# Graph network with batch norm, then gated multi-head attention with residual norm

A Trainium2 kernel in Tile, and a series of changes to it. Each change is traced through the code, then its result is given.

The kernel aggregates node features over a normalised adjacency, applies a two-layer MLP with batch norm, and then runs four-head attention with a graph-gated query and layer norms, over 16 batches of 1024 tokens and 256 channels. In `fast`, work is queued by `put` into slots, eight per batch; each pass of the `t` loop issues two slots of pieces and then four attention steps made of `scores`, `exps`, `sums` and `attend`. PE does the products into PSUM tiles, ScalarE the exponentials and affine steps, VectorE and GpSimd the sums and norms, and several transposes go through DRAM tiles and 32×32 VectorE blocks. The code order is the issue order under `manual_schedule`; semaphores come from each tile's recorded reads and writes, and tiles of one tag share a fixed number of slots. `values_load` returns a flag on the denominators' range; `general` holds a softmax with its maximum.

## The inputs

The reference program's inputs, by name, type and shape:

~~~text
x: float32 [16, 1024, 256]
adj: float32 [1024, 1024]
L0_gnn_W1: float32 [512, 256]
L0_gnn_b1: float32 [512]
L0_gnn_g1: float32 [512]
L0_gnn_be1: float32 [512]
L0_gnn_W2: float32 [256, 512]
L0_gnn_b2: float32 [256]
L0_gnn_g2: float32 [256]
L0_gnn_be2: float32 [256]
L1_gnn_para: float32 [1, 256, 32, 32]
L1_gnn_kv_w: float32 [256, 512]
~~~

## The kernel

This version passes the check below. Parts that the changes do not touch are left out, as marked.

~~~python
from contextlib import ExitStack
import concourse.bass as bass
import concourse.tile as tile
from concourse import mybir
from concourse.bass import ts
from concourse.masks import make_identity
from concourse._compat import with_exitstack
F32 = mybir.dt.float32
AF = mybir.ActivationFunctionType
OP = mybir.AluOpType
AX = mybir.AxisListType
PSUM = bass.MemoryType.PSUM
DRAM = bass.MemoryType.DRAM
P = 128
EPS = 1e-5
HEADS = 4
@with_exitstack
def gnn_norm_attention_kernel(
    ctx: ExitStack,
    tc: tile.TileContext,
    x: bass.AP,
    adj: bass.AP,
# ... lines 23 to 33 left out
):
    nc = tc.nc
    B, N, C = x.shape
    H = W1.shape[0]
    NT = N // P
    CT = C // P
    HT = H // P
    FB = 512
    NH = N // FB
    HD = C // HEADS
    scale = (1.0 + 1e-6) / (HD**0.5 + 1e-6)
    const = ctx.enter_context(tc.tile_pool(name="const", bufs=1))
    dram = ctx.enter_context(tc.tile_pool(name="dram", bufs=1, space=DRAM))
    ctx.enter_context(tc.manual_schedule())
    ident = const.tile([P, P], F32, name="ident")
    make_identity(nc, ident)
    ones = const.tile([P, 1], F32, name="ones")
    nc.vector.memset(ones, 1.0)
    mhalf = const.tile([P, NT], F32, name="mhalf")
    nc.vector.memset(mhalf, -0.5)
    def rsqrt(dst, src, add):
        n = src.shape[1]
        if add:
            nc.gpsimd.tensor_scalar(dst, src, add, None, op0=OP.add)
            src = dst
        nc.gpsimd.tensor_tensor(dst, src, mhalf[:, :n], OP.pow)
    def load_vec(src, n, name):
        t = const.tile([P, n], F32, name=name)
        with nc.allow_non_contiguous_dma(reason="a few hundred numbers"):
            nc.sync.dma_start(t, src.rearrange("(c p) -> p c", p=P))
        return t
    yT_all = dram.tile([B, NT, C, P], F32, name="yT")
    y_chunk = [[yT_all[b][:, ts(c, P), :].rearrange("i p n -> p i n") for c in range(CT)] for b in range(B)]
    Q = 32
    NQ = P // Q
    y_blk = [yT_all[b].rearrange("i (d e) (q n) -> q e (i d) n", e=Q, q=NQ) for b in range(B)]
    DR = 8
    CD = C + HEADS * DR
    o_dram = {(b, h): dram.tile([NT // NH, CD, P], F32, name=f"o{b}_{h}") for b in range(B) for h in range(NH)}
    x1_dram = {
        (b, j): dram.tile([CT, 2 * P, P], F32, name=f"x1_{b}_{j}") for b in range(2, B) for j in range(NT // 2)
    }
    st2_dram = dram.tile([2, C], F32, name="st2_d")
    c_dram = [dram.tile([NT, P], F32, name=f"crow_d{b}") for b in range(B)]
    AR = 4
    LDP = 2
    s2 = const.tile([P, CT], F32, name="s2")
    t2 = const.tile([P, CT], F32, name="t2")
    def seven(product, u, v, out, done=lambda i, j: None):
        nc.scalar.copy(u, product(1))
        yield
        nc.vector.tensor_add(out[0][0], product(2), u)
# ... lines 86 to 102 left out
    with ExitStack() as l0:
        w0 = l0.enter_context(tc.tile_pool(name="w0", bufs=1))
        hp = l0.enter_context(tc.tile_pool(name="hp", bufs=9))
        W1T = w0.tile([P, CT, H], F32, name="W1T")
        W2T = w0.tile([P, HT, C], F32, name="W2T")
        st1 = w0.tile([P, HT, B * NH, 6], F32, name="st1")
        units = [(b, h) for b in range(B) for h in range(NH)]
        KEEP = 4
        h_dram = [dram.tile([P, HT, FB], F32, name=f"h{u}") for u in range(len(units) - KEEP)]
        hT = {}
        st2 = w0.tile([P, CT, B * NH, 6], F32, name="st2")
        aggT = []
        def bn_moments(st, c, name):
            mv = w0.tile([P, 2], F32, name=f"mv_{name}{c}")
            nc.vector.bn_aggr(mv, st[:, c].rearrange("p k s -> p (k s)"))
            rs = w0.tile([P, 1], F32, name=f"rs_{name}{c}")
            rsqrt(rs, mv[:, 1:2], EPS)
            return mv, rs
        def bn_affine(mv, rs, c, g, be, bias, s, t, name):
            col = slice(c, c + 1)
            mu = w0.tile([P, 1], F32, name=f"mu_{name}{c}")
            nc.vector.tensor_add(mu, mv[:, 0:1], bias[:, col])
            nc.vector.tensor_sub(mu, bias[:, col], mu)
            nc.vector.tensor_mul(s[:, col], rs, g[:, col])
            nc.vector.scalar_tensor_tensor(t[:, col], mu, s[:, col], be[:, col], op0=OP.mult, op1=OP.add)
        s1 = w0.tile([P, HT], F32, name="s1")
        t1 = w0.tile([P, HT], F32, name="t1")
        with ExitStack() as ph1:
            ahp = ph1.enter_context(tc.tile_pool(name="ahp", bufs=1))
            xp = ph1.enter_context(tc.tile_pool(name="xp", bufs=2))
            tmp = ph1.enter_context(tc.tile_pool(name="tmp", bufs=1))
            aggp = ph1.enter_context(tc.tile_pool(name="aggp", bufs=2))
            ps = ph1.enter_context(tc.tile_pool(name="ps1", bufs=4, space=PSUM))
            adj_r = adj.rearrange("(c p) m -> p c m", p=P)
            A = []
            for i in range(0, NT, 2):
                t = hp.tile([P, 2, N], F32, tag="h", name=f"A{i}")
# ... lines 140 to 142 left out
            def load_x(b):
                if b < B:
                    xts[b] = xp.tile([P, NT, C], F32, tag="x", name=f"x{b}")
                    nc.sync.dma_start(xts[b], x[b].rearrange("(c p) d -> p c d", p=P))
            wn = xp.tile([P, HT * C + CT * H], F32, tag="x", name="wn")
# ... lines 148 to 155 left out
            AhT = ahp.tile([P, NT, N], F32, name="AhT")
            KB = FB // P
            row = w0.tile([P, NT], F32, name="row")
            col = w0.tile([P, NH, NT], F32, name="col")
            diag = w0.tile([P, NT], F32, name="diag")
            scr = w0.tile([P, P], F32, name="scr")
            junk = aggp.tile([P, CT, N], F32, tag="agg", name="junk")
            for h in range(NH):
# ... lines 164 to 174 left out
                for j in range(NT):
                    p = ps.tile([P, FB], F32, tag="ah"[j % 2], name="pat")
# ... lines 177 to 183 left out
            deg = w0.tile([P, NT], F32, name="deg")
# ... lines 185 to 187 left out
            dinv = w0.tile([P, NT], F32, name="dinv")
            rsqrt(dinv, deg, 0.0)
            def scale_half(h):
                p = ps.tile([P, FB], F32, tag="h", name="pdr")
                for k in range(KB):
                    i = h * KB + k
                    nc.tensor.transpose(p[:, ts(k, P)], dinv[:, i : i + 1].to_broadcast([P, P]), ident)
                for j in range(NT):
                    t = AhT[:, j, ts(h, FB)]
                    nc.vector.scalar_tensor_tensor(t, t, dinv[:, j : j + 1], p, op0=OP.mult, op1=OP.mult)
            for c in range(HT):
                p = ps.tile([P, FB], F32, tag="a", name="pw1")
# ... lines 200 to 202 left out
            for c in range(CT):
                p = ps.tile([P, FB], F32, tag="a", name="pw2")
# ... lines 205 to 209 left out
            KN = NT // 2
            bq = [[AhT[:, i * KN : (i + 1) * KN, ts(h, FB)] for h in range(NH)] for i in range(2)]
            T = ahp.tile([P, 3, KN, FB], F32, name="T")
            t3, t2_, t4 = (T[:, i] for i in range(3))
            sx = {}
            def sums_b():
                nc.vector.tensor_sub(t3, bq[1][1], bq[0][1])
                nc.vector.tensor_sub(bq[0][1], bq[0][1], bq[0][0])
                nc.vector.tensor_sub(t2_, bq[1][1], bq[0][1])
                nc.vector.tensor_sub(t4, bq[1][0], t2_)
            def blocks_x(b):
                return [[xts[b][:, i * KN : (i + 1) * KN, ts(c, P)] for i in range(2)] for c in range(CT)]
            def sums_x(b):
                if b < B:
                    (x00, x01), (x10, x11) = blocks_x(b)
                    t = xp.tile([P, 3, KN, P], F32, tag="s", name=f"sx{b}")
                    nc.gpsimd.tensor_sub(t[:, 0], x00, x10)
                    nc.gpsimd.tensor_add(x10, x10, x11)
                    nc.gpsimd.tensor_sub(t[:, 1], x10, x00)
                    nc.gpsimd.tensor_sub(t[:, 2], x01, t[:, 1])
                    sx[b] = t
            def aggregate(b):
                g = aggp.tile([P, CT, N], F32, tag="agg", name=f"agg{b}")
                aggT.append(g)
                out_q = [[g[:, c, ts(h, FB)] for h in range(NH)] for c in range(CT)]
                if b == 0:
                    for h in range(NH):
                        for c in range(CT):
                            p = ps.tile([P, FB], F32, tag="a", name="pa")
# ... lines 239 to 249 left out
                else:
# ... lines 251 to 254 left out
                    def product(n):
                        p = ps.tile([P, FB], F32, tag="a", name="pa")
                        for k in range(KN):
                            nc.tensor.matmul(p, xs[n][:, k, :], bs[n][:, k, :], start=(k == 0), stop=(k == KN - 1))
                        return p
                    u, v = (tmp.tile([P, FB], F32, tag=n, name=f"{n}{b}") for n in "uv")
                    yield from seven(product, u, v, out_q)
                load_x(b + 2)
            HH = H // 2
            wq = [[W1T[:, j, ts(i, HH)] for j in range(CT)] for i in range(2)]
            SW = w0.tile([P, 4, HH], F32, name="SW")
            def sums_w():
                nc.gpsimd.tensor_add(SW[:, 0], wq[1][0], wq[1][1])
                nc.gpsimd.tensor_sub(SW[:, 1], SW[:, 0], wq[0][0])
                nc.gpsimd.tensor_sub(SW[:, 2], wq[0][0], wq[1][0])
                nc.gpsimd.tensor_sub(SW[:, 3], wq[0][1], SW[:, 1])
            def hidden_blocks(b):
# ... lines 272 to 275 left out
                for u in unit:
                    hT[u] = hp.tile([P, HT, FB], F32, tag="h", name=f"hT{u}")
                nc.gpsimd.tensor_sub(b01, b11, b01)
                def half(f):
                    def product(n):
                        p = ps.tile([P, FB], F32, tag="h", name="ph")
                        nc.tensor.matmul(p, ws[n][:, ts(f, P)], bs[n], start=True, stop=True)
                        return p
                    def done(i, h):
                        nc.vector.bn_stats(st1[:, i * (HT // 2) + f, unit[h], :], out_q[i][h])
                    out_q = [[hT[unit[h]][:, i * (HT // 2) + f, :] for h in range(NH)] for i in range(2)]
                    u, v = (tmp.tile([P, FB], F32, tag=f"{n}{f}", name=f"{n}{f}_{b}") for n in "uv")
                    return seven(product, u, v, out_q, done)
# ... lines 289 to 303 left out
            def hidden(b, h, f):
                p = ps.tile([P, FB], F32, tag="h", name="ph")
                for k in range(CT):
                    nc.tensor.matmul(
                        p,
                        W1T[:, k, ts(f, P)],
                        aggT[b][:, k, ts(h, FB)],
                        start=(k == 0),
                        stop=(k == CT - 1),
                    )
                return p
# ... lines 315 to 324 left out
            for f in range(HT):
                for h in range(NH):
                    u = (B - 1) * NH + h
                    if f == 0:
                        hT[u] = hp.tile([P, HT, FB], F32, tag="h", name=f"hT{u}")
# ... lines 330 to 333 left out
        right = lambda name, bufs: ctx.enter_context(tc.tile_pool(name=name, bufs=bufs, side="right"))
# ... lines 335 to 337 left out
        RD = keep.tile([P, B * NT + 1, HEADS], F32, name="RD")
        ones32 = keep.tile([P, 32], F32, name="ones32")
        stq = keep.tile([P, 2, C // Q], F32, name="stq")
        nc.gpsimd.memset(ones32, 1.0)
        kvw = keep.tile([P, CT, 2 * C], F32, name="kvw")
        para_sb = keep.tile([P, CT, N], F32, name="para_sb")
# ... lines 344 to 346 left out
        def load_adj():
            n = len(adjs)
            if n < B * NT:
                t = adjp.tile([P, N], F32, tag="adj", name=f"adj{n}")
                nc.sync.dma_start(t, adj[ts(n % NT, P), :])
                adjs.append(t)
        def load_weights(k):
            if k == 1:
                nc.sync.dma_start(kvw, kv_w.rearrange("(c p) f -> p c f", p=P))
            if 1 <= k <= AR:
                load_adj()
            if k == NT // 2 + 1:
                nc.sync.dma_start(para_sb, para.rearrange("o (c p) h w -> p c (o h w)", p=P))
        def load(b, j):
            shape = [P, CT, 2 * P] if b == 0 else [P, 2, C]
            yts[b, j] = ldp.tile(shape, F32, tag="yt", name=f"yt{b}_{j}")
            xrs[b, j] = ldp.tile([P, 2, C], F32, tag="xr", name=f"xr{b}_{j}")
            fetch_rows(b, j)
# ... lines 365 to 377 left out
        with ExitStack() as ph2:
            yp = ph2.enter_context(tc.tile_pool(name="yp", bufs=3))
            tmp = ph2.enter_context(tc.tile_pool(name="tmp2", bufs=2))
            ps = ph2.enter_context(tc.tile_pool(name="ps2", bufs=8, space=PSUM, reuse_waits="tile"))
            KF = HT // 2
            wq = [[W2T[:, j * KF : (j + 1) * KF, ts(i, P)] for j in range(2)] for i in range(CT)]
            SV = tmp.tile([P, 4, KF, P], F32, tag="SV", bufs=1, name="SV")
# ... lines 385 to 389 left out
            KB_ = KEEP // NH
            pairs = [list(range(B - KB_, B))] + [[b, b + 1] for b in range(0, B - KB_, 2)]
            def fetch(u):
                hT[u] = hp.tile([P, HT, FB], F32, tag="h", name=f"hL{u}")
                nc.sync.dma_start(hT[u], h_dram[u])
            def first(u, fs=range(HT)):
                for f in fs:
                    nc.scalar.activation(
                        hT[u][:, f, :], hT[u][:, f, :], AF.Relu, bias=t1[:, f : f + 1], scale=s1[:, f : f + 1]
                    )
            mom = {}
            def second(b, lead, final):
# ... lines 402 to 405 left out
                ys = [yp.tile([P, CT, FB], F32, tag="y", bufs=4, name=f"y{u}") for u in unit]
                def product(n):
                    p = ps.tile([P, FB], F32, tag="a", name="po")
                    for k in range(KF):
                        nc.tensor.matmul(p, ws[n][:, k, :], bs[n][:, k, :], start=(k == 0), stop=(k == KF - 1))
                    return p
                def done(c, h):
                    nc.vector.bn_stats(st2[:, c, b * NH + h, :], ys[h][:, c, :])
                    if final and (c, h) in ((1, 1), (0, 1)):
                        mom[c] = bn_moments(st2, c, "bn2")
                    if final and (c, h) == (0, 1):
                        for k in (1, 0):
                            bn_affine(*mom[k], k, g2t, be2t, b2t, s2, t2, "bn2")
                u, v = (tmp.tile([P, FB], F32, tag=n, name=f"{n}2_{b}") for n in "uv")
# ... lines 420 to 441 left out
            for k, pair in enumerate(pairs):
# ... lines 443 to 446 left out
                if not ahead:
                    for j in range(LDP):
                        load(0, j)
                    for j in range(LDP, NT // 2):
                        t = accp.tile([P, 2, FB], F32, tag="acc", name=f"first{j}")
# ... lines 452 to 460 left out
    NP = HEADS // 2
    den_lo, den_hi = 1e-20, 1e30
    def ln_stats(sm, r, name):
        n = r.shape[1]
        mv = sm.tile([P, n, 2], F32, tag="mv", name=f"mv_{name}")
        for a in range(n):
            st = sm.tile([P, 6], F32, tag="st", bufs=2, name=f"st_{name}_{a}")
            nc.vector.bn_stats(st, r[:, a, :])
            nc.vector.bn_aggr(mv[:, a, :], st)
        rs = sm.tile([P, n], F32, tag="rs", name=f"rs_{name}")
        rsqrt(rs, mv[:, :, 1], EPS)
        return mv, rs
    def ln_apply(r, mv, rs):
        nc.vector.tensor_scalar(r, r, mv[:, 0, 0:1], rs, op0=OP.subtract, op1=OP.mult)
    def fast():
      with ExitStack() as fx:
        pool = lambda name, bufs, **k: fx.enter_context(tc.tile_pool(name=name, bufs=bufs, **k))
# ... lines 478 to 493 left out
        def bn2(b, j):
            for c in range(CT):
                t = yts[b, j][:, c, :]
                nc.scalar.activation(t, t, AF.Identity, bias=t2[:, c : c + 1], scale=s2[:, c : c + 1])
        def constants_q():
            with nc.allow_non_contiguous_dma(reason="a few hundred numbers"):
                for k, t in enumerate((s2, t2)):
                    nc.sync.dma_start(st2_dram[k].rearrange("(k p) -> p k", p=P), t)
                for q in range(NQ):
                    nc.sync.dma_start(
                        stq[q * Q : (q + 1) * Q], st2_dram.rearrange("s (d e) -> e s d", e=Q)
                    )
        def bn2_q(b, j):
            y = yts[b, j].rearrange("p a (d n) -> p a d n", n=Q)
            for k, op in enumerate((OP.mult, OP.add)):
                sc = stq[:, k, :].unsqueeze(1).unsqueeze(3).to_broadcast([P, 2, C // Q, Q])
                nc.gpsimd.tensor_tensor(y, y, sc, op)
        def rows(b, j):
            x1s[b, j] = x1p.tile([P, 2, C], F32, tag="x1", name=f"x1_{b}_{j}")
            nc.vector.transpose(x1s[b, j].rearrange("p a c -> p (a c)"), yts[b, j].rearrange("p a c -> p (a c)"))
            nc.vector.tensor_add(x1s[b, j], x1s[b, j], xrs[b, j])
        def begin(b):
            x1Ts[b] = x1Tp.tile([P, CT, N], F32, tag="x1T", name=f"x1T_{b}")
            css[b] = sm.tile([P, NT], F32, tag="cs", bufs=2, name=f"cs_{b}")
        def ln1_a(b, j):
            if b == 0:
                p = ps_t.tile([P, 2, C], F32, tag="t", name="py")
# ... lines 521 to 523 left out
                x1s[b, j] = x1p.tile([P, 2, C], F32, tag="x1", name=f"x1_{b}_{j}")
                nc.vector.tensor_add(x1s[b, j], p, xrs[b, j])
            mv, rs = ln_stats(sm, x1s[b, j], f"a{b}_{j}")
            nm = sm.tile([P, 2], F32, tag="nm", name=f"nm_a{b}_{j}")
# ... lines 528 to 531 left out
            mvs[b, j] = nm, rs
        def ln1_b(b, j):
            nm, rs = mvs.pop((b, j))
            for a in range(2):
                r = x1s[b, j][:, a, :]
                i = 2 * j + a
                nc.scalar.activation(
                    r, r, AF.Identity, bias=nm[:, a : a + 1], scale=rs[:, a : a + 1], accum_out=css[b][:, i : i + 1]
                )
        XB = {}
        def put_x1(b, j):
            for c in range(CT):
                nc.sync.dma_start(
                    x1_dram[b, j][c].rearrange("(a p) f -> p a f", p=P), x1s[b, j][:, :, ts(c, P)]
                )
        def get_x1(b, j):
            t = XB[b, j] = ldp.tile([P, CT * 2 * P], F32, tag="yt", name=f"xb{b}_{j}")
            blk = x1_dram[b, j].rearrange("c (m n) (q f) -> q n (c m) f", n=Q, q=NQ)
            for q in range(NQ):
                nc.sync.dma_start(
                    t[q * Q : (q + 1) * Q].rearrange("p (m f) -> p m f", f=Q), blk[q]
                )
        def x1_v(b, j):
            nc.vector.transpose(x1Ts[b][:, :, ts(j, 2 * P)], XB.pop((b, j)).rearrange("p (c n) -> p c n", c=CT))
        def x1_t(b, j):
            p = ps_t.tile([P, CT, 2 * P], F32, tag="t", name="px")
            for a in range(2):
                for c in range(CT):
                    nc.tensor.transpose(p[:, c, ts(a, P)], x1s[b, j][:, a, ts(c, P)], ident)
            nc.vector.tensor_copy(x1Ts[b][:, :, ts(j, 2 * P)], p)
        def means(b):
            nc.vector.tensor_scalar_mul(css[b], css[b], 1.0 / C)
            hcs[b] = sm.tile([P, NT], F32, tag="hcs", bufs=2, name=f"hcs_{b}")
            nc.vector.tensor_scalar_mul(hcs[b], css[b], 0.5)
        def crow(b):
            crows[b] = crp.tile([P, N], F32, tag="crow", name=f"crow_{b}")
            if b == 0:
                for h in range(NH):
                    p = ps_t.tile([P, FB], F32, tag="t", name="pc")
                    for k in range(FB // P):
                        j = h * (FB // P) + k
                        nc.tensor.transpose(p[:, ts(k, P)], css[b][:, j : j + 1].to_broadcast([P, P]), ident)
                    nc.scalar.copy(crows[b][:, ts(h, FB)], p)
                return
            p = ps_t.tile([P, FB], F32, tag="t", name="pc")
            nc.tensor.transpose(p[:NT, :P], css[b], ident)
            t = crows[b][:NT, :P]
            nc.scalar.copy(t, p[:NT, :P])
            nc.sync.dma_start(c_dram[b], t)
            nc.sync.dma_start(crows[b], c_dram[b].rearrange("j p -> (j p)").partition_broadcast(P))
        SIGNED = 5
        def wg_a(b, i):
            t = wgp.tile([P, N], F32, tag="wg", name=f"wg_{b}_{i}")
            wgs[b, i] = t
            if i < SIGNED:
                nc.scalar.activation(t, crows[b], AF.Tanh, bias=hcs[b][:, i : i + 1], scale=-0.5)
            else:
                nc.scalar.activation(t, crows[b], AF.Abs, bias=css[b][:, i : i + 1], scale=-1.0)
                nc.scalar.activation(t, t, AF.Tanh, scale=-0.5)
        def wg_b(b, i):
            t = wgs[b, i]
            if i < SIGNED:
                ti = t.bitcast(mybir.dt.int32)
                nc.vector.tensor_scalar(ti, ti, -(2**31), None, op0=OP.bitwise_or)
            nc.vector.scalar_tensor_tensor(t, t, 1.0, adjs[b * NT + i], op0=OP.add, op1=OP.mult)
            load_adj()
        def gate(b, i):
            wg_a(b, i)
            for k in range(i - 2, i + 1) if i == NT - 1 else (i - 2,):
                if k >= 0:
                    wg_b(b, k)
        def keys(b, c, h):
            if h == 0:
                kTs[b, c] = kp.tile([P, N], F32, tag="kT", name=f"kT_{b}_{c}")
            p = ps_t.tile([P, FB], F32, tag="t", name="pk")
            for k in range(CT):
                nc.tensor.matmul(
                    p, kvw[:, k, ts(c, P)], x1Ts[b][:, k, ts(h, FB)], start=(k == 0), stop=(k == CT - 1)
                )
            (nc.vector.tensor_copy if b == 0 else nc.scalar.copy)(kTs[b, c][:, ts(h, FB)], p)
        def values(b, j):
            if j == 0:
                vs[b] = vp.tile([P, NT, C], F32, tag="v", name=f"v_{b}")
            p = ps_t.tile([P, FB], F32, tag="t", name="pv")
# ... lines 616 to 625 left out
        def graph(b, m):
            h, c, k = m // (CT * NT), m // NT % CT, m % NT
            if k == 0:
                pg[b] = ps_t.tile([P, FB], F32, tag="t", name="pg")
            nc.tensor.matmul(
                pg[b], x1s[b, k // 2][:, k % 2, ts(c, P)], wgs[b, k][:, ts(h, FB)], start=(k == 0), stop=(k == NT - 1)
            )
            if k == NT - 1:
                queries(b, c, h, pg[b])
        def queries(b, c, h, p):
            qs = qTs[b, c, h] = qp.tile([P, FB], F32, tag="qT", name=f"qT_{b}_{c}_{h}")
            nc.vector.tensor_mul(qs, p, para_sb[:, c, ts(h, FB)])
            nc.vector.tensor_scalar(qs, qs, 0.0, scale, op0=OP.max, op1=OP.mult)
        def step(g):
            b, s = divmod(g, NS)
            hf, pair, cp = s // (NP * NT // 2), s // (NT // 2) % NP, s % (NT // 2)
            return b, hf, pair, cp
        def scores(g):
            b, hf, pair, cp = step(g)
            for a in range(2):
                cb = 2 * cp + a
                t = ps_s.tile([P, 2, FB], F32, tag="s", name=f"s{g}_{a}")
# ... lines 648 to 657 left out
        def exps(g):
            for a in range(2):
                E[g, a] = ep.tile([P, 2, FB], F32, tag="e", name=f"e{g}_{a}")
                nc.scalar.activation(E[g, a], S.pop((g, a)), AF.Exp)
        def sums(g):
            b, hf, pair, cp = step(g)
            if cp == 0:
                ACC[b, hf, pair] = accp.tile([P, 2, FB], F32, tag="acc", name=f"acc{g}")
                nc.vector.tensor_add(ACC[b, hf, pair], E[g, 0], E[g, 1])
            else:
                for a in range(2):
                    nc.vector.tensor_add(ACC[b, hf, pair], ACC[b, hf, pair], E[g, a])
        def by_pe(b, hf):
            return b == B - 1 and hf == NH - 1
        def attend(g):
            b, hf, pair, cp = step(g)
            if cp == 0:
                O[b, hf, pair] = [ps_t.tile([P, FB], F32, tag="t", name=f"o{g}_{r}") for r in range(2)]
            for a in range(2):
                cb = 2 * cp + a
                for r in range(2):
                    for h in range(2):
                        nc.tensor.matmul(
                            O[b, hf, pair][r][h * HD : (h + 1) * HD, :],
                            vs[b][r * HD : (r + 1) * HD, cb, pair * P + h * HD : pair * P + (h + 1) * HD],
                            E[g, a][r * HD : (r + 1) * HD, h, :],
                            start=(cb == 0),
                            stop=(cb == NT - 1),
                        )
                E.pop((g, a))
            if cp == NT // 2 - 1:
                t = otp.tile([P, FB], F32, tag=f"ot{pair}", bufs=1, name=f"ot{g}")
                o = O.pop((b, hf, pair))
                nc.scalar.copy(t, o[0])
                nc.vector.tensor_add(t, o[1], t)
                if by_pe(b, hf):
                    OT[b, hf, pair] = t
                else:
                    put_o(b, hf, slice(pair * P, (pair + 1) * P), t)
        def put_o(b, hf, rows_, t):
            nc.sync.dma_start(
                o_dram[b, hf][:, rows_, :].rearrange("i p n -> p i n"), t.rearrange("p (i n) -> p i n", n=P)
            )
        def dens(b, hf):
            p = ps_t.tile([P, FB], F32, tag="t", name="pd")
            for pair in range(NP):
                acc = ACC.pop((b, hf, pair))
                for h in range(2):
                    k = 32 * (2 * pair + h)
                    nc.tensor.matmul(p[k : k + 32, :], ones32, acc[:, h, :], start=True, stop=True)
            DT[b, hf] = otp.tile([P, FB], F32, tag="dt", bufs=1, name=f"dt{b}_{hf}")
            nc.scalar.copy(DT[b, hf], p)
            if not by_pe(b, hf):
                for k in range(HEADS):
                    put_o(b, hf, slice(C + k * DR, C + (k + 1) * DR), DT[b, hf][32 * k : 32 * k + DR, :])
        R = {}
        KB = FB // P
        def recips(b, hf):
            p = ps_t.tile([P, KB, P], F32, tag="t", name="pr")
            for k in range(KB):
                nc.tensor.transpose(p[:, k, :], DT[b, hf][:, ts(k, P)], ident)
            i = b * NT + hf * KB
            nc.vector.reciprocal(
                RD[:, i : i + KB, :], p.rearrange("p k (h r) -> p k h r", r=32)[:, :, :, 0]
            )
        OB = {}
        def back(b, j):
            hf, k = divmod(2 * j, KB)
            p = OB[b, j] = ps_t.tile([P, 2, C], F32, tag="t", name="pf")
            for a in range(2):
                for pair in range(NP):
                    nc.tensor.transpose(p[:, a, ts(pair, P)], OT[b, hf, pair][:, ts(k + a, P)], ident)
        def fetch_o(b, j):
            hf, k = divmod(2 * j, KB)
            t = OB[b, j] = otp.tile([P, 2, CD], F32, tag="ob", bufs=2, name=f"ob{b}_{j}")
            blk = o_dram[b, hf].rearrange("i (d e) (q n) -> q e (i d) n", e=Q, q=NQ)
            for q in range(NQ):
                nc.sync.dma_start(
                    t[q * Q : (q + 1) * Q].rearrange("p a (d n) -> p (a d) n", n=Q),
                    blk[q][:, ts(k // 2, 2 * CD // Q), :],
                )
        def finish_a(b, j):
            hf, k = divmod(2 * j, KB)
            pool_r = (rp, "r") if b < B - 1 or not by_pe(b, hf) else (x1p, "x1")
            rd = RD[:, b * NT + 2 * j : b * NT + 2 * j + 2, :]
            if by_pe(b, hf):
                r = pool_r[0].tile([P, 2, C], F32, tag=pool_r[1], name=f"r_{b}_{j}")
                p = OB.pop((b, j))
            else:
                t = pool_r[0].tile([P, 2, CD], F32, tag=pool_r[1], name=f"r_{b}_{j}")
                nc.vector.transpose(
                    t.rearrange("p a c -> p (a c)"), OB.pop((b, j)).rearrange("p a c -> p (a c)")
                )
                nc.vector.reciprocal(rd, t[:, :, C:].rearrange("p a (h r) -> p a h r", r=DR)[:, :, :, 0])
                p = r = t[:, :, :C]
            nc.vector.tensor_mul(
                r.rearrange("p a (h d) -> p a h d", h=HEADS),
                p.rearrange("p a (h d) -> p a h d", h=HEADS),
                rd.unsqueeze(3).to_broadcast([P, 2, HEADS, HD]),
            )
            nc.vector.tensor_add(r, r, x1s.pop((b, j)))
            mv, rs = ln_stats(sm, r, f"z{b}_{j}")
            nm = sm.tile([P, 2], F32, tag="nm", name=f"nm_{b}_{j}")
            for a in range(2):
                nc.gpsimd.tensor_scalar(
                    nm[:, a : a + 1], mv[:, a, 0:1], rs[:, a : a + 1], -1.0, op0=OP.mult, op1=OP.mult
                )
            R[b, j] = (r, rs, nm)
        def finish_b(b, j):
            r, rs, nm = R.pop((b, j))
            for a in range(2):
                nc.scalar.activation(
                    r[:, a, :], r[:, a, :], AF.Identity, bias=nm[:, a : a + 1], scale=rs[:, a : a + 1]
                )
            nc.sync.dma_start(out[b, ts(j, 2 * P), :].rearrange("(a p) c -> p a c", p=P), r)
        last = (B - 1) * NT
        def range_so_far():
            flat = RD[:, :last, :].rearrange("p a h -> p (a h)")
            for k, op in enumerate((OP.max, OP.max, OP.min, OP.min)):
                if k % 2 == 0:
                    nc.vector.tensor_reduce(RD[:, B * NT, k : k + 1], flat, AX.X, op)
                else:
                    nc.vector.tensor_copy(RD[:, B * NT, k : k + 1], RD[:, B * NT, k - 1 : k])
        badi = []
        def range_all():
            flat = RD[:, last:, :].rearrange("p a h -> p (a h)")
            mm = sm.tile([P, 4], F32, tag="mm", bufs=1, name="mm")
            nc.vector.tensor_reduce(mm[:, 0:1], flat, AX.X, OP.max)
            nc.vector.tensor_reduce(mm[:, 1:2], flat, AX.X, OP.min)
            nc.vector.tensor_scalar(mm[:, 2:3], mm[:, 0:1], 1.0 / den_lo, None, op0=OP.is_le)
            nc.vector.tensor_scalar(mm[:, 3:4], mm[:, 1:2], 1.0 / den_hi, None, op0=OP.is_ge)
            pf = ps_t.tile([P, FB], F32, tag="t", name="pflag")
            nc.tensor.matmul(pf[:1, :2], ones, mm[:, 2:4], start=True, stop=True)
            bad = sm.tile([1, 2], F32, tag="bad", bufs=1, name="bad")
            nc.vector.tensor_scalar(bad, pf[:1, :2], -1.0, float(P), op0=OP.mult, op1=OP.add)
            badi.append(keep.tile([1, 1], mybir.dt.int32, name="badi"))
            nc.vector.tensor_add(badi[0], bad[:, 0:1], bad[:, 1:2])
        NS = NT // 2 * NP * NH
        NC = NS // 2
        NK = NT // 2
        at, between = {}, {}
        def put(w, t, f, *a):
            at.setdefault(w * NC + t, []).append((f, a))
        WG = (3, 3, 2)
        KV = (2, 3, 3)
        QG = (4, 6, 5, 5, 6, 6)
        for b in range(B):
            for hf in range(NH):
                t = (hf + 1) * (NC // NH)
                put(b, t, dens, b, hf)
                if by_pe(b, hf):
                    put(b, t, recips, b, hf)
                for k in range(KB // 2):
                    j = hf * (KB // 2) + k
                    if b * NH + hf < B * NH - 3:
                        t_f, t_a, t_b = (t + 1, t + 2 + k, t + 6 + k) if hf == 0 else (t + 1, t + 4 + k, t + 6 + k)
                    elif not by_pe(b, hf):
                        t_f, t_a, t_b = t, t + 2 * k, t + 2 + 2 * k if b < B - 1 else (t + 2, NC + 1)[k]
                        if b == B - 1 and k == 0:
                            between[(b * NC + t_b) * 2 + NK // 2] = [(finish_b, (b, j))]
                            t_b = None
                    else:
                        t_f, t_a, t_b = t, t + 1 + k, t + 2 + k
                    put(b, t_f, back if by_pe(b, hf) else fetch_o, b, j)
                    if t_a == t:
                        between[(b * NC + t) * 2 + NK // 2] = [(finish_a, (b, j))]
                    else:
                        put(b, t_a, finish_a, b, j)
                    if t_b is not None:
                        put(b, t_b, finish_b, b, j)
            if b == 0:
                continue
            if b > 1:
                put(b - 2, 2, begin, b)
                for j in range(NT // 2):
                    put(b - 2, j, load, b, j)
                    put(b - 2, j + 1, bn2_q, b, j)
                    put(b - 2, j + 2, rows, b, j)
                    put(b - 2, j + 2, ln1_a, b, j)
                    put(b - 2, j + 3, ln1_b, b, j)
                    put(b - 2, j + 3, put_x1, b, j)
                    put(b - 2, 5 + j // 2 * 2, get_x1, b, j)
                    put(b - 2, min(6 + j, NC), x1_v, b, j)
                put(b - 2, NC - 2, means, b)
                put(b - 2, NC - 1, crow, b)
            i = 0
            for t, n in enumerate(WG):
                for i in range(i, i + n):
                    put(b - 1, t, gate, b, i)
                i += 1
            kv = [(keys, (b, c, h)) for h in range(NH) for c in range(CT)]
# ... lines 849 to 863 left out
        short = (dens, recips, x1_t, back)
        def is_short(fa):
            f, a = fa
            return f in short
        long = (keys, values, graph)
        def spread(few, many):
            res, done = [], 0
            for k, fa in enumerate(few):
                upto = len(many) * (k + 1) // (len(few) + 1)
                res += many[done:upto] + [fa]
                done = upto
            return res + many[done:]
        def arrange(pieces):
            first = []
            gates = [fa for fa in pieces if fa[0] is gate]
            many = [fa for fa in pieces if fa[0] in long]
            first += [fa for fa in pieces if fa[0] is bn2_q]
            alone = [fa for fa in pieces if fa[0] in (dens, back, recips, crow)]
            few = [fa for fa in pieces if fa not in first + gates + many + alone]
            few.sort(key=lambda fa: rank.get(fa[0], len(rank)))
            few_pe = [fa for fa in few if is_short(fa)]
            order = spread(many, few_pe) if len(many) < len(few_pe) else spread(few_pe, many)
            if few_pe and many and order[0][0] in long:
                order.remove(few_pe[0])
                order.insert(0, few_pe[0])
            for fa in few:
                if not is_short(fa):
                    at_ = 0
                    for k, o in enumerate(order):
                        if o[0] in rank and rank[o[0]] <= rank.get(fa[0], len(rank)):
                            at_ = k + 1
                    order.insert(at_, fa)
            if any(fa[0] is graph for fa in many):
                order = gates + order
            else:
                order = spread(order, gates)
            for fs, k in (((dens, back), 1), ((recips,), 2)):
                k = ([n for n, fa in enumerate(order) if fa[0] in long] + [len(order)] * 3)[k]
                order[k:k] = [fa for fa in alone if fa[0] in fs]
            if any(fa[0] is dens for fa in alone):
                k = [fa[0] for fa in order].index(dens)
                late = [fa for fa in order[:k] if fa[0] is fetch_o]
                order = [fa for fa in order[:k] if fa not in late] + [order[k]] + late + order[k + 1 :]
            return first + order + [fa for fa in alone if fa[0] is crow]
        def gate0(i):
            wg_a(0, i)
            wg_b(0, i)
        PG0 = []
        def graph0(k):
            if k == 0:
                PG0.extend(ps_s.tile([P, 2, FB], F32, tag="s", name=f"pg0_{h}") for h in range(NH))
            for h in range(NH):
                for c in range(CT):
                    nc.tensor.matmul(
                        PG0[h][:, c, :],
                        x1s[0, k // 2][:, k % 2, ts(c, P)],
                        wgs[0, k][:, ts(h, FB)],
                        start=(k == 0),
                        stop=(k == NT - 1),
                    )
            if k == NT - 1:
                for h in range(NH):
                    for c in range(CT):
                        queries(0, c, h, PG0[h][:, c, :])
# ... lines 928 to 965 left out
        second_rows = {
            0: [(bn2_q, 2)],
            1: [(bn2_q, 3)],
            2: [(ln1_b, 0)],
            3: [(rows, 2), (ln1_a, 2), (ln1_b, 1)],
            4: [(x1_t, 0), (rows, 3), (ln1_a, 3)],
            5: [(ln1_b, 2), (x1_t, 1)],
            6: [(ln1_b, 3), (means, None), (x1_t, 2), (crow, None)],
            7: [(x1_t, 3)],
        }
        def opening(s):
            k = s + NC
            if 0 <= k < NC:
                for i in range(3 + 2 * k, min(5 + 2 * k, NT)):
                    gate0(i)
                graph0(k)
                for f, j in second_rows[k]:
                    f(1) if j is None else f(1, j)
        for t in range(-NC // 2, max(max(at) // 2, nsteps // NK - 1) + 1):
            g = NK * t
            now = [p for s in (2 * t, 2 * t + 1) for p in [(opening, (s,))] + arrange(at.get(s, []))]
            behind = max((k + 1 for k, fa in enumerate(now) if is_short(fa)), default=0)
            for k in range(len(now) + 1):
                if k == behind and 0 <= g < nsteps:
                    sums(g)
                if k < len(now):
                    f, a = now[k]
                    f(*a)
            for k in range(g, g + NK):
                if 0 <= k + 1 < nsteps:
                    scores(k + 1)
                    exps(k + 1)
                if 0 <= k < nsteps:
                    if k > g:
                        sums(k)
                    attend(k)
                for f, a in between.pop(k, ()):
                    f(*a)
        return nc.values_load(
# ... lines 1005 to 1010 left out
    def general(b):
      with ExitStack() as gx:
        one = gx.enter_context(tc.tile_pool(name="one", bufs=1))
        two = gx.enter_context(tc.tile_pool(name="two", bufs=2))
        sm = gx.enter_context(tc.tile_pool(name="smg", bufs=2))
        ps_s = gx.enter_context(tc.tile_pool(name="gs", bufs=1, space=PSUM))
        ps_t = gx.enter_context(tc.tile_pool(name="gt", bufs=2, space=PSUM))
        ps_o = gx.enter_context(tc.tile_pool(name="go", bufs=1, space=PSUM))
        yt = one.tile([P, CT, N], F32, name="g_yt")
# ... lines 1020 to 1024 left out
        x1 = one.tile([P, NT, C], F32, name="g_x1")
        nc.sync.dma_start(x1, x[bass.ds(b, 1)].rearrange("o (c p) d -> p (o c) d", p=P))
        x1T = one.tile([P, CT, N], F32, name="g_x1T")
        cs = one.tile([P, NT], F32, name="g_cs")
# ... lines 1029 to 1032 left out
        for j in range(NT):
            r = x1[:, j, :]
            p = ps_t.tile([P, FB], F32, tag="t", name="g_py")
# ... lines 1036 to 1040 left out
            p = ps_t.tile([P, FB], F32, tag="t", name="g_px")
# ... lines 1042 to 1045 left out
        crow = one.tile([P, N], F32, name="g_crow")
        for j in range(NT):
            p = ps_t.tile([P, FB], F32, tag="t", name="g_pc")
            nc.tensor.transpose(p[:, :P], cs[:, j : j + 1].to_broadcast([P, P]), ident)
            nc.scalar.copy(crow[:, ts(j, P)], p[:, :P])
        wg = one.tile([P, NT, N], F32, name="g_wg")
        for i in range(NT):
# ... lines 1053 to 1055 left out
            at_ = two.tile([P, N], F32, tag="adj", name=f"g_adj{i}")
            nc.sync.dma_start(at_, adj[ts(i, P), :])
            nc.vector.scalar_tensor_tensor(t, t, 1.0, at_, op0=OP.add, op1=OP.mult)
        kT = one.tile([P, CT, N], F32, name="g_kT")
        qT = one.tile([P, CT, N], F32, name="g_qT")
        v = one.tile([P, NT, C], F32, name="g_v")
        for c in range(CT):
            for h in range(NH):
                p = ps_t.tile([P, FB], F32, tag="t", name="g_pk")
# ... lines 1065 to 1069 left out
                p = ps_t.tile([P, FB], F32, tag="t", name="g_pg")
# ... lines 1071 to 1077 left out
        for j in range(NT):
            p = ps_t.tile([P, FB], F32, tag="t", name="g_pv")
# ... lines 1080 to 1082 left out
        for i in range(NT):
            o = ps_o.tile([P, C], F32, tag="o", name="g_o")
            den = sm.tile([P, HEADS], F32, tag="den", name="g_den")
            for h in range(HEADS):
                p0 = (h % 2) * HD
                s = ps_s.tile([P, N], F32, tag="s", name="g_s")
# ... lines 1089 to 1096 left out
                nm = sm.tile([P, 1], F32, tag="nm", name="g_nm")
                nc.vector.reduce_max(nm, s, AX.X, negate=True)
                e = two.tile([P, N], F32, tag="e", name="g_e")
                nc.scalar.activation(e, s, AF.Exp, bias=nm, scale=1.0, accum_out=den[:, h : h + 1])
                et = two.tile([P, N], F32, tag="et", name="g_et")
                for m in range(NH):
                    p = ps_t.tile([P, FB], F32, tag="t", name="g_pe")
# ... lines 1104 to 1111 left out
            r = two.tile([P, C], F32, tag="r", name="g_r")
# ... lines 1113 to 1121 left out
_INS = [
# ... lines 1123 to 1135 left out
_OUTS = [((16, 1024, 256), "float32")]
def kernel(**inputs):
# ... lines 1138 to 1144 left out
    for name in _INS:
        a = _np.ascontiguousarray(inputs[name])
        arrays[f"in_{name}_dram"] = a
        args.append(
            nc.dram_tensor(f"in_{name}_dram", a.shape, _mybir.dt.from_np(a.dtype), kind="ExternalInput").ap()
        )
    for i, (shape, dtype) in enumerate(_OUTS):
        dt = _mybir.dt.from_np(_np.dtype(dtype))
        args.append(nc.dram_tensor(f"out_{i}_dram", shape, dt, kind="ExternalOutput").ap())
# ... lines 1154 to 1159 left out
~~~

## The check

Each version is built for the chip and then run in the instruction-level simulator with its race detector on. The run must end, and the outputs must be finite and agree with the reference within bounds. A version can fail by a data race (a PSUM bank conflict among them), a semaphore race, a deadlock, NaN or inf, wrong values, a read of memory that it has not written, or a refusal by the build. The simulator fills memory that was never written with NaN and refuses most reads of bytes that still belong to an earlier tile. Tile gives a tile its slot at its first write; tiles of one tag take their slots in the order in which the code first writes them, while other ready work may be reordered; a deadlock over slots is found when the kernel is built.

## Change 1, to the kernel above

~~~diff
--- before.py
+++ after.py
@@ -573,11 +573,8 @@
                         nc.tensor.transpose(p[:, ts(k, P)], css[b][:, j : j + 1].to_broadcast([P, P]), ident)
                     nc.scalar.copy(crows[b][:, ts(h, FB)], p)
                 return
-            p = ps_t.tile([P, FB], F32, tag="t", name="pc")
-            nc.tensor.transpose(p[:NT, :P], css[b], ident)
-            t = crows[b][:NT, :P]
-            nc.scalar.copy(t, p[:NT, :P])
-            nc.sync.dma_start(c_dram[b], t)
+            with nc.allow_non_contiguous_dma(reason="a thousand numbers"):
+                nc.sync.dma_start(c_dram[b].rearrange("j p -> p j"), css[b])
             nc.sync.dma_start(crows[b], c_dram[b].rearrange("j p -> (j p)").partition_broadcast(P))
         SIGNED = 5
         def wg_a(b, i):
@@ -813,9 +810,6 @@
                         t_f, t_a, t_b = (t + 1, t + 2 + k, t + 6 + k) if hf == 0 else (t + 1, t + 4 + k, t + 6 + k)
                     elif not by_pe(b, hf):
                         t_f, t_a, t_b = t, t + 2 * k, t + 2 + 2 * k if b < B - 1 else (t + 2, NC + 1)[k]
-                        if b == B - 1 and k == 0:
-                            between[(b * NC + t_b) * 2 + NK // 2] = [(finish_b, (b, j))]
-                            t_b = None
                     else:
                         t_f, t_a, t_b = t, t + 1 + k, t + 2 + k
                     put(b, t_f, back if by_pe(b, hf) else fetch_o, b, j)
@@ -823,8 +817,7 @@
                         between[(b * NC + t) * 2 + NK // 2] = [(finish_a, (b, j))]
                     else:
                         put(b, t_a, finish_a, b, j)
-                    if t_b is not None:
-                        put(b, t_b, finish_b, b, j)
+                    put(b, t_b, finish_b, b, j)
             if b == 0:
                 continue
             if b > 1:
@@ -970,7 +963,7 @@
             3: [(rows, 2), (ln1_a, 2), (ln1_b, 1)],
             4: [(x1_t, 0), (rows, 3), (ln1_a, 3)],
             5: [(ln1_b, 2), (x1_t, 1)],
-            6: [(ln1_b, 3), (means, None), (x1_t, 2), (crow, None)],
+            6: [(ln1_b, 3), (x1_t, 2)],
             7: [(x1_t, 3)],
         }
         def opening(s):
@@ -980,7 +973,10 @@
                     gate0(i)
                 graph0(k)
                 for f, j in second_rows[k]:
-                    f(1) if j is None else f(1, j)
+                    f(1, j)
+                if k == NC - 1:
+                    means(1)
+                    crow(1)
         for t in range(-NC // 2, max(max(at) // 2, nsteps // NK - 1) + 1):
             g = NK * t
             now = [p for s in (2 * t, 2 * t + 1) for p in [(opening, (s,))] + arrange(at.get(s, []))]
~~~

The change writes `css[b]` to `c_dram[b]` by one transposed DMA instead of a PE transpose and copy, runs `means(1)` and `crow(1)` after the last opening rows, and queues the last batch's early `finish_b` through `put`. Two things are to be checked: whether `crows[b]` receives the means in the order `wg_a` reads, and whether that `finish_b` lets every `"r"` slot be released in time.

`ln1_b` writes `accum_out=css[b][:, i : i + 1]`, so `css[b][p, j]` belongs to token 128j + p. The view `c_dram[b].rearrange("j p -> p j")` puts that element at word 128j + p, and `"j p -> (j p)"` reads the words in token order onto every partition. The Trainium skill's page "DMA: Bandwidth & Descriptors" says a queue does not order two DMAs; `c_dram[b]` is a pool tile, so the load waits for the store's completion. For batch 1 the calls stand at k = 7, after `ln1_b(1, 3)` at k = 6 and ahead of `gate` in slots 0 to 2. `wg_a` reads the right means.

`finish_a(15, 0)` sits in `between` at step (120 + 4) * 2 + 2 = 250. `put` places its `finish_b` in slot 126, issued ahead of step 252, so `R` is filled. `finish_a(15, 1)` shares slot 126, and (14, 3) closes in slot 124, so two `"r"` tiles are open. The tag holds at least two: in batch 0, `finish_a` takes slots 6 and 7 while `finish_b` comes in 10 and 11. Results (15, 2) and (15, 3) use `"x1"`.

Verdict: it passes the check.

Result: the version passed the check.

## Change 2, to the kernel above

~~~diff
--- before.py
+++ after.py
@@ -67,9 +67,7 @@
     Q = 32
     NQ = P // Q
     y_blk = [yT_all[b].rearrange("i (d e) (q n) -> q e (i d) n", e=Q, q=NQ) for b in range(B)]
-    DR = 8
-    CD = C + HEADS * DR
-    o_dram = {(b, h): dram.tile([NT // NH, CD, P], F32, name=f"o{b}_{h}") for b in range(B) for h in range(NH)}
+    o_dram = {(b, h): dram.tile([NT // NH, C, P], F32, name=f"o{b}_{h}") for b in range(B) for h in range(NH)}
     x1_dram = {
         (b, j): dram.tile([CT, 2 * P, P], F32, name=f"x1_{b}_{j}") for b in range(2, B) for j in range(NT // 2)
     }
@@ -693,11 +691,10 @@
                 if by_pe(b, hf):
                     OT[b, hf, pair] = t
                 else:
-                    put_o(b, hf, slice(pair * P, (pair + 1) * P), t)
-        def put_o(b, hf, rows_, t):
-            nc.sync.dma_start(
-                o_dram[b, hf][:, rows_, :].rearrange("i p n -> p i n"), t.rearrange("p (i n) -> p i n", n=P)
-            )
+                    nc.sync.dma_start(
+                        o_dram[b, hf][:, ts(pair, P), :].rearrange("i p n -> p i n"),
+                        t.rearrange("p (i n) -> p i n", n=P),
+                    )
         def dens(b, hf):
             p = ps_t.tile([P, FB], F32, tag="t", name="pd")
             for pair in range(NP):
@@ -707,9 +704,6 @@
                     nc.tensor.matmul(p[k : k + 32, :], ones32, acc[:, h, :], start=True, stop=True)
             DT[b, hf] = otp.tile([P, FB], F32, tag="dt", bufs=1, name=f"dt{b}_{hf}")
             nc.scalar.copy(DT[b, hf], p)
-            if not by_pe(b, hf):
-                for k in range(HEADS):
-                    put_o(b, hf, slice(C + k * DR, C + (k + 1) * DR), DT[b, hf][32 * k : 32 * k + DR, :])
         R = {}
         KB = FB // P
         def recips(b, hf):
@@ -729,31 +723,29 @@
                     nc.tensor.transpose(p[:, a, ts(pair, P)], OT[b, hf, pair][:, ts(k + a, P)], ident)
         def fetch_o(b, j):
             hf, k = divmod(2 * j, KB)
-            t = OB[b, j] = otp.tile([P, 2, CD], F32, tag="ob", bufs=2, name=f"ob{b}_{j}")
+            t = OB[b, j] = otp.tile([P, 2, C], F32, tag="ob", bufs=2, name=f"ob{b}_{j}")
             blk = o_dram[b, hf].rearrange("i (d e) (q n) -> q e (i d) n", e=Q, q=NQ)
             for q in range(NQ):
                 nc.sync.dma_start(
                     t[q * Q : (q + 1) * Q].rearrange("p a (d n) -> p (a d) n", n=Q),
-                    blk[q][:, ts(k // 2, 2 * CD // Q), :],
+                    blk[q][:, ts(k // 2, 2 * C // Q), :],
                 )
         def finish_a(b, j):
             hf, k = divmod(2 * j, KB)
-            pool_r = (rp, "r") if b < B - 1 or not by_pe(b, hf) else (x1p, "x1")
-            rd = RD[:, b * NT + 2 * j : b * NT + 2 * j + 2, :]
+            pool_r = (rp, "r") if b < B - 1 else (x1p, "x1")
+            r = pool_r[0].tile([P, 2, C], F32, tag=pool_r[1], name=f"r_{b}_{j}")
             if by_pe(b, hf):
-                r = pool_r[0].tile([P, 2, C], F32, tag=pool_r[1], name=f"r_{b}_{j}")
                 p = OB.pop((b, j))
             else:
-                t = pool_r[0].tile([P, 2, CD], F32, tag=pool_r[1], name=f"r_{b}_{j}")
+                p = r
                 nc.vector.transpose(
-                    t.rearrange("p a c -> p (a c)"), OB.pop((b, j)).rearrange("p a c -> p (a c)")
+                    r.rearrange("p a c -> p (a c)"), OB.pop((b, j)).rearrange("p a c -> p (a c)")
                 )
-                nc.vector.reciprocal(rd, t[:, :, C:].rearrange("p a (h r) -> p a h r", r=DR)[:, :, :, 0])
-                p = r = t[:, :, :C]
+            rd = RD[:, b * NT + 2 * j : b * NT + 2 * j + 2, :].rearrange("p a h -> p (a h)")
             nc.vector.tensor_mul(
-                r.rearrange("p a (h d) -> p a h d", h=HEADS),
-                p.rearrange("p a (h d) -> p a h d", h=HEADS),
-                rd.unsqueeze(3).to_broadcast([P, 2, HEADS, HD]),
+                r.rearrange("p a (h d) -> p (a h) d", h=HEADS),
+                p.rearrange("p a (h d) -> p (a h) d", h=HEADS),
+                rd.unsqueeze(2).to_broadcast([P, 2 * HEADS, HD]),
             )
             nc.vector.tensor_add(r, r, x1s.pop((b, j)))
             mv, rs = ln_stats(sm, r, f"z{b}_{j}")
@@ -805,17 +797,13 @@
             for hf in range(NH):
                 t = (hf + 1) * (NC // NH)
                 put(b, t, dens, b, hf)
-                if by_pe(b, hf):
-                    put(b, t, recips, b, hf)
+                put(b, t, recips, b, hf)
                 for k in range(KB // 2):
                     j = hf * (KB // 2) + k
                     if b * NH + hf < B * NH - 3:
                         t_f, t_a, t_b = (t + 1, t + 2 + k, t + 6 + k) if hf == 0 else (t + 1, t + 4 + k, t + 6 + k)
                     elif not by_pe(b, hf):
                         t_f, t_a, t_b = t, t + 2 * k, t + 2 + 2 * k if b < B - 1 else (t + 2, NC + 1)[k]
-                        if b == B - 1 and k == 0:
-                            between[(b * NC + t_b) * 2 + NK // 2] = [(finish_b, (b, j))]
-                            t_b = None
                     else:
                         t_f, t_a, t_b = t, t + 1 + k, t + 2 + k
                     put(b, t_f, back if by_pe(b, hf) else fetch_o, b, j)
@@ -823,8 +811,7 @@
                         between[(b * NC + t) * 2 + NK // 2] = [(finish_a, (b, j))]
                     else:
                         put(b, t_a, finish_a, b, j)
-                    if t_b is not None:
-                        put(b, t_b, finish_b, b, j)
+                    put(b, t_b, finish_b, b, j)
             if b == 0:
                 continue
             if b > 1:
@@ -900,10 +887,6 @@
             for fs, k in (((dens, back), 1), ((recips,), 2)):
                 k = ([n for n, fa in enumerate(order) if fa[0] in long] + [len(order)] * 3)[k]
                 order[k:k] = [fa for fa in alone if fa[0] in fs]
-            if any(fa[0] is dens for fa in alone):
-                k = [fa[0] for fa in order].index(dens)
-                late = [fa for fa in order[:k] if fa[0] is fetch_o]
-                order = [fa for fa in order[:k] if fa not in late] + [order[k]] + late + order[k + 1 :]
             return first + order + [fa for fa in alone if fa[0] is crow]
         def gate0(i):
             wg_a(0, i)
~~~

The change stops sending denominators through `o_dram`, takes `RD` from `recips` for every half, uses the `"x1"` tag for all of the last batch's results, and queues every `finish_b` through `put`. Two things are to be checked: whether `recips` writes each `RD` row before `finish_a` multiplies by it, and whether the `"x1"` slots taken by `r` can be released before `finish_a` writes them.

`arrange` inserts `dens` ahead of a slot's second `long` piece and `recips` ahead of the third, each at the end of the list where the slot has too few, so `DT[b, hf]` is copied before `recips` transposes it. `recips` fills `RD` rows 8b + 4hf to 8b + 4hf + 3 in slot t; `finish_a` reads rows 8b + 2j and 8b + 2j + 1. Its earliest places are the `between` step of the same pass, behind every queued piece, and slot t + 1 in the last half. Each row is written first. The two pairs store rows 0 to 255, all that `o_dram` now has.

`rows` writes the tiles of batch 15 in slots 106 to 109. In slot 107 the live `"x1"` tiles are (12, 2), (12, 3), four of batch 13, four of batch 14, (15, 0) and (15, 1): the tag holds at least twelve. `finish_a` pops batch 13 by slot 117 and batch 14 by slot 122. From step 250 on, four `x1s` and four `r` need eight slots. `finish_b(15, 0)` in slot 126 follows its `finish_a` at step 250.

Verdict: it passes the check.

Result: the version passed the check.

## Change 3, to the kernel above

~~~diff
--- before.py
+++ after.py
@@ -805,17 +805,13 @@
             for hf in range(NH):
                 t = (hf + 1) * (NC // NH)
                 put(b, t, dens, b, hf)
-                if by_pe(b, hf):
-                    put(b, t, recips, b, hf)
+                put(b, t, recips, b, hf)
                 for k in range(KB // 2):
                     j = hf * (KB // 2) + k
                     if b * NH + hf < B * NH - 3:
                         t_f, t_a, t_b = (t + 1, t + 2 + k, t + 6 + k) if hf == 0 else (t + 1, t + 4 + k, t + 6 + k)
                     elif not by_pe(b, hf):
                         t_f, t_a, t_b = t, t + 2 * k, t + 2 + 2 * k if b < B - 1 else (t + 2, NC + 1)[k]
-                        if b == B - 1 and k == 0:
-                            between[(b * NC + t_b) * 2 + NK // 2] = [(finish_b, (b, j))]
-                            t_b = None
                     else:
                         t_f, t_a, t_b = t, t + 1 + k, t + 2 + k
                     put(b, t_f, back if by_pe(b, hf) else fetch_o, b, j)
~~~

The change queues `recips` for every half, while `finish_a` still computes reciprocals from the fetched denominators, and queues the last batch's early `finish_b` through `put` alone. Two things are to be checked: whether the extra `pr` tiles find a free `"t"` slot among the open accumulators, and whether `finish_b(B - 1, 0)` runs after its `finish_a` and before its `"r"` slot is needed again.

`recips` takes one `[P, KB, P]` tile of tag `"t"`, 2 KiB per partition, among the queued pieces that run ahead of a pass's four steps. `attend` takes its two `O` tiles at `cp == 0` and reads both at `cp == 3` within those four steps, so none is open while queued pieces run. `graph` holds one `pg` between its pieces, and `dens` empties `pd` by `nc.scalar.copy(DT[b, hf], p)` ahead of `recips`. So `pr` needs a second slot beside `pg`, and the `O` pair alone already takes two of the tag at once. `nc.vector.reciprocal` reads `pr` in the same call and releases it.

`finish_a(15, 0)` stands in `between` at step 124 * 2 + 2 = 250. With `t_b` = 6 its `finish_b` goes into slot 126, issued before step 252, so `R.pop` finds its entry. The only later `"r"` tile is (15, 1), written in slot 126 too. Two are open there, and batch 0 holds two itself: `finish_a` in slots 6 and 7, `finish_b` in 10 and 11.

Verdict: it passes the check.

Result: the version passed the check.

## Change 4, on top of change 2

~~~diff
--- before.py
+++ after.py
@@ -797,7 +797,8 @@
             for hf in range(NH):
                 t = (hf + 1) * (NC // NH)
                 put(b, t, dens, b, hf)
-                put(b, t, recips, b, hf)
+                if by_pe(b, hf):
+                    put(b, t, recips, b, hf)
                 for k in range(KB // 2):
                     j = hf * (KB // 2) + k
                     if b * NH + hf < B * NH - 3:
@@ -953,7 +954,7 @@
             3: [(rows, 2), (ln1_a, 2), (ln1_b, 1)],
             4: [(x1_t, 0), (rows, 3), (ln1_a, 3)],
             5: [(ln1_b, 2), (x1_t, 1)],
-            6: [(ln1_b, 3), (means, None), (x1_t, 2), (crow, None)],
+            6: [(ln1_b, 3), (x1_t, 2)],
             7: [(x1_t, 3)],
         }
         def opening(s):
@@ -963,7 +964,10 @@
                     gate0(i)
                 graph0(k)
                 for f, j in second_rows[k]:
-                    f(1) if j is None else f(1, j)
+                    f(1, j)
+                if k == NC - 1:
+                    means(1)
+                    crow(1)
         for t in range(-NC // 2, max(max(at) // 2, nsteps // NK - 1) + 1):
             g = NK * t
             now = [p for s in (2 * t, 2 * t + 1) for p in [(opening, (s,))] + arrange(at.get(s, []))]
~~~

The change queues `recips` only for the half that `by_pe` selects, and runs `means(1)` and `crow(1)` after the last entry of `second_rows`. Two things are to be checked: whether all four `ln1_b` calls precede `means(1)` and `crows[1]` is filled before `wg_a` reads it, and whether every entry of `RD` that `finish_a` and `range_so_far` read has been written.

`second_rows` calls `ln1_b(1, j)` at k = 2, 3, 5 and 6, each filling columns 2j and 2j + 1 of `css[1]`. `means(1)` and `crow(1)` run at k = 7, behind all eight columns. The `opening` calls use slots -8 to -1, and `gate(1, i)` is queued in slots 0 to 2, so `crows[1]` is loaded before `wg_a` reads it. This place holds.

In the version it starts from, `finish_a` computes no reciprocal; rows 0 to 127 of `RD` have one writer, the `nc.vector.reciprocal` in `recips`. `by_pe` is true only for b = 15 and hf = 1, where `i` = 15 * 8 + 4 = 124. So rows 124 to 127 are written and rows 0 to 123 never are.

`finish_a(0, 0)` in slot 6 takes `rd` from rows 0 and 1, and its `nc.vector.tensor_mul` reads them. `range_so_far` reads rows 0 to 119, equally unwritten. `RD` is allocated after the `ph1` pools closed, where bytes can still belong to their tiles and no write has made them its own, so that read of `RD` is refused; a chip would scale by stale bytes.

Verdict: it reads memory that it has not written, or goes out of bounds.

Result: the version read memory that it had not written, or went out of bounds.

~~~text
RuntimeError: Attempt to read data for sbuf tensor RD_2345 (id: 219) accessed memory that's potentially conflicting with
  - agg15_2141 (line 230, id: 196)
~~~

## Change 5, on top of change 2

~~~diff
--- before.py
+++ after.py
@@ -691,10 +691,11 @@
                 if by_pe(b, hf):
                     OT[b, hf, pair] = t
                 else:
-                    nc.sync.dma_start(
-                        o_dram[b, hf][:, ts(pair, P), :].rearrange("i p n -> p i n"),
-                        t.rearrange("p (i n) -> p i n", n=P),
-                    )
+                    put_o(b, hf, slice(pair * P, (pair + 1) * P), t)
+        def put_o(b, hf, rows_, t):
+            nc.sync.dma_start(
+                o_dram[b, hf][:, rows_, :].rearrange("i p n -> p i n"), t.rearrange("p (i n) -> p i n", n=P)
+            )
         def dens(b, hf):
             p = ps_t.tile([P, FB], F32, tag="t", name="pd")
             for pair in range(NP):
@@ -953,7 +954,7 @@
             3: [(rows, 2), (ln1_a, 2), (ln1_b, 1)],
             4: [(x1_t, 0), (rows, 3), (ln1_a, 3)],
             5: [(ln1_b, 2), (x1_t, 1)],
-            6: [(ln1_b, 3), (means, None), (x1_t, 2), (crow, None)],
+            6: [(ln1_b, 3), (x1_t, 2)],
             7: [(x1_t, 3)],
         }
         def opening(s):
@@ -963,7 +964,10 @@
                     gate0(i)
                 graph0(k)
                 for f, j in second_rows[k]:
-                    f(1) if j is None else f(1, j)
+                    f(1, j)
+                if k == NC - 1:
+                    means(1)
+                    crow(1)
         for t in range(-NC // 2, max(max(at) // 2, nsteps // NK - 1) + 1):
             g = NK * t
             now = [p for s in (2 * t, 2 * t + 1) for p in [(opening, (s,))] + arrange(at.get(s, []))]
~~~

The change moves the store of attention outputs into a helper, `put_o`, and runs `means(1)` and `crow(1)` after the last entry of `second_rows`. Two things are to be checked: whether `put_o` writes every `o_dram` row that `fetch_o` reads back, and whether `css[1]` is complete before `means(1)` and `crows[1]` is filled before the second batch's first `wg_a`.

`attend` calls `put_o` for pair 0 with rows 0 to 127 and for pair 1 with rows 128 to 255. `o_dram[b, hf]` is `[NT // NH, C, P]` with C = 256, and the view `"i p n -> p i n"` covers all four chunks, so both stores fill it. `fetch_o` loads 2 * 256 / 32 = 16 of the 32 blocks per call, all inside those rows, and the DRAM tile orders it behind the stores. `put_o` is a name in `fast` that is bound before the `t` loop first calls `attend`.

`ln1_b(1, j)` runs at k = 2, 3, 5 and 6 and writes columns 2j and 2j + 1 of `css[1]`; `means(1)` at k = 7 therefore scales eight finished columns. `crow(1)` copies the transposed means into `crows[1][:8, :128]`, stores them to `c_dram[1]` and loads the broadcast over the same tile; the load waits for the store that reads those bytes. The step k = 7 is slot -1, and `gate(1, i)` starts in slot 0, so `wg_a` reads a filled row.

Verdict: it passes the check.

Result: the version passed the check.

## Change 6, on top of change 1

~~~diff
--- before.py
+++ after.py
@@ -704,9 +704,6 @@
                     nc.tensor.matmul(p[k : k + 32, :], ones32, acc[:, h, :], start=True, stop=True)
             DT[b, hf] = otp.tile([P, FB], F32, tag="dt", bufs=1, name=f"dt{b}_{hf}")
             nc.scalar.copy(DT[b, hf], p)
-            if not by_pe(b, hf):
-                for k in range(HEADS):
-                    put_o(b, hf, slice(C + k * DR, C + (k + 1) * DR), DT[b, hf][32 * k : 32 * k + DR, :])
         R = {}
         KB = FB // P
         def recips(b, hf):
~~~

The change removes from `dens` the loop that stores rows of `DT` to `o_dram` for halves that `by_pe` does not select. Two things are to be checked: whether the `"dt"` slot is still released for the next half's `dens`, and whether rows `C` to `CD` of `o_dram` are written before `fetch_o` loads them for the reciprocals in `finish_a`.

`DT[b, hf]` has tag `"dt"` with `bufs=1`. In a half that `by_pe` does not select, its one remaining access is `nc.scalar.copy(DT[b, hf], p)`, since `recips` is queued for (15, 1) only. The slot is released when that copy completes, and the next `dens` comes four slots later. The slot holds.

`o_dram[0, 0]` has CD = 256 + 4 * 8 = 288 rows per chunk. `attend` stores rows 0 to 127 and 128 to 255 through `put_o`; the removed loop was the only writer of rows 256 to 287. `fetch_o(0, 0)` in slot 5 still loads `2 * CD // Q` = 18 blocks of 32 rows for each quarter. Blocks 8 and 17 are rows 256 to 287 of the two chunks, which nothing has written, so they hold NaN in the simulator.

`finish_a(0, 0)` in slot 6 transposes them into `t[:, :, C:]` and takes their reciprocals into `rd`. A chip would divide by stale DRAM words instead.

Verdict: it produces NaN or inf.

Result: the version produced NaN or inf.

~~~text
NonfiniteError: o0_0_72 has 2048 nan elements, 11.11111111111111%
~~~

## Change 7, on top of change 2

~~~diff
--- before.py
+++ after.py
@@ -953,7 +953,7 @@
             3: [(rows, 2), (ln1_a, 2), (ln1_b, 1)],
             4: [(x1_t, 0), (rows, 3), (ln1_a, 3)],
             5: [(ln1_b, 2), (x1_t, 1)],
-            6: [(ln1_b, 3), (means, None), (x1_t, 2), (crow, None)],
+            6: [(ln1_b, 3), (x1_t, 2)],
             7: [(x1_t, 3)],
         }
         def opening(s):
@@ -963,7 +963,10 @@
                     gate0(i)
                 graph0(k)
                 for f, j in second_rows[k]:
-                    f(1) if j is None else f(1, j)
+                    f(1, j)
+                if k == NC - 1:
+                    means(1)
+                    crow(1)
         for t in range(-NC // 2, max(max(at) // 2, nsteps // NK - 1) + 1):
             g = NK * t
             now = [p for s in (2 * t, 2 * t + 1) for p in [(opening, (s,))] + arrange(at.get(s, []))]
~~~

The change takes `means` and `crow` out of `second_rows` and runs them for batch 1 after the last opening step's rows, behind `x1_t(1, 3)`. Two things are to be checked: whether every column of `css[1]` is accumulated before `means(1)` scales it, and whether `crow(1)` gets its `"t"` slot and fills `crows[1]` before the first `wg_a(1, i)` reads it.

`ln1_b(1, j)` writes `css[1]` columns 2j and 2j + 1 through `accum_out`. `second_rows` calls it for j = 0, 1, 2, 3 at k = 2, 3, 5 and 6, and the new lines run after the row loop of k = NC - 1 = 7. All eight columns are accumulated when `means(1)` multiplies them by `1.0 / C`, and `hcs[1]` is taken from the scaled values.

`x1_t(1, 3)` is the last row entry, and its `px` is read by `nc.vector.tensor_copy` in the same call. `graph0` accumulates in tag `"s"`, and `attend` needs `0 <= k`, so no `O` tile exists in slot -1. `crow(1)` gets a `"t"` slot for `pc`, and its copy releases it. The `"crow"` slot is free of gates too, because `gate0(7)` at k = 2 is the last reader of `crows[0]`. The store to `c_dram[1]` and the broadcast load are ordered by that tile. `gate(1, 0)` is queued in slot 0, behind slot -1, so `wg_a` reads the loaded means.

Verdict: it passes the check.

Result: the version passed the check.

## Change 8, on top of change 7

~~~diff
--- before.py
+++ after.py
@@ -887,6 +887,10 @@
             for fs, k in (((dens, back), 1), ((recips,), 2)):
                 k = ([n for n, fa in enumerate(order) if fa[0] in long] + [len(order)] * 3)[k]
                 order[k:k] = [fa for fa in alone if fa[0] in fs]
+            if any(fa[0] is dens for fa in alone):
+                k = [fa[0] for fa in order].index(dens)
+                late = [fa for fa in order[:k] if fa[0] is fetch_o]
+                order = [fa for fa in order[:k] if fa not in late] + [order[k]] + late + order[k + 1 :]
             return first + order + [fa for fa in alone if fa[0] is crow]
         def gate0(i):
             wg_a(0, i)
~~~

The change makes `arrange` move any `fetch_o` queued ahead of `dens` in the same slot to just behind it. Two things are to be checked: whether the rebuilt `order` keeps every piece exactly once with `dens` still ahead of `recips`, and whether each moved `fetch_o` still fills its `"ob"` tile before the `finish_a` that pops it.

Only slots 120 and 124 hold a `fetch_o` beside a `dens`: halves (14, 1) and (15, 0) use `t_f` = t, while other fetches are in t + 1. The rebuilt list is `order[:k]` without `late`, then `order[k]`, then `late`, then `order[k + 1 :]`. Pieces are distinct pairs of function and arguments, so each stands once. `recips` was inserted after `dens`, ahead of the third `long` piece or at the end, so it lies in `order[k + 1 :]` and stays behind.

Slot 120 fetches (14, 2) and (14, 3). `finish_a(14, 2)` is in `between` at step 120 * 2 + 2 = 242, behind every queued piece of that pass, and `finish_a(14, 3)` is in slot 122. Slot 124 fetches (15, 0) and (15, 1), popped at step 250 and in slot 126. `"ob"` has `bufs=2`: (14, 0) and (14, 1) are popped in slots 118 and 119, and (14, 2) and (14, 3) before slot 124, so each pair finds two released slots. The stores that `fetch_o` reads were issued by `attend` in the two preceding passes, one pair in each.

Verdict: it passes the check.

Result: the version passed the check.
